# A change to a kernel

A Trainium2 kernel in raw Bass. Each change is traced through the code before it is run; then its result is given, and at the end why.

## The inputs

The reference program's inputs, by name, type and shape:

~~~text
L0_attn_in_features: float32 [32, 256, 128]
L0_attn_Wq: float32 [128, 128]
L0_attn_Wk: float32 [128, 128]
L0_attn_Wv: float32 [128, 128]
L0_attn_Wo: float32 [128, 128]
L0_ffn_integration_weight: float32 [128]
L0_ffn_mu: float32 [128]
L0_ffn_router_w1: float32 [128, 32]
L0_ffn_router_b1: float32 [32]
L0_ffn_router_w2: float32 [32, 8]
L0_ffn_router_b2: float32 [8]
L0_ffn_halt_w1: float32 [128, 32]
L0_ffn_halt_b1: float32 [32]
L0_ffn_halt_w2: float32 [32, 1]
L0_ffn_halt_b2: float32 [1]
L0_ffn_expert_w1: float32 [8, 256, 64]
L0_ffn_expert_b1: float32 [8, 64]
L0_ffn_expert_w2: float32 [8, 64, 384]
L0_ffn_expert_b2: float32 [8, 384]
L0_ffn_shared_w1: float32 [256, 64]
L0_ffn_shared_b1: float32 [64]
L0_ffn_shared_w2: float32 [64, 384]
L0_ffn_shared_b2: float32 [384]
L0_ffn_shared_weight: float32 []
L0_ffn_refine_w1: float32 [128, 256]
L0_ffn_refine_b1: float32 [256]
L0_ffn_refine_w2: float32 [256, 128]
L0_ffn_refine_b2: float32 [128]
L1_attn_time_maa_x: float32 [1, 1, 128]
L1_attn_time_maa_rg: float32 [1, 1, 128]
L1_attn_time_maa_wa: float32 [1, 1, 128]
L1_attn_time_maa_k: float32 [1, 1, 128]
L1_attn_time_maa_v: float32 [1, 1, 128]
L1_attn_time_maa_w1: float32 [128, 128]
L1_attn_time_maa_w2: float32 [4, 32, 128]
L1_attn_time_decay: float32 [1, 1, 128]
L1_attn_time_decay_w1: float32 [128, 64]
L1_attn_time_decay_w2: float32 [64, 128]
L1_attn_time_faaaa: float32 [1, 1, 2, 64]
L1_attn_time_aaaaa: float32 [1, 1, 128]
L1_attn_time_aaa_w1: float32 [128, 16]
L1_attn_time_aaa_w2: float32 [16, 128]
L1_attn_time_kkk_w1: float32 [128, 16]
L1_attn_time_kkk_w2: float32 [16, 128]
L1_attn_gate_w1: float32 [128, 128]
L1_attn_gate_w2: float32 [128, 128]
L1_attn_ma_w1: float32 [128, 16]
L1_attn_ma_w2: float32 [16, 128]
L1_attn_time_misc_a: float32 [1, 1, 128]
L1_attn_mk_w1: float32 [128, 16]
L1_attn_mk_w2: float32 [16, 128]
L1_attn_time_misc_k: float32 [1, 1, 128]
L1_attn_w_receptance: float32 [128, 128]
L1_attn_w_key: float32 [128, 128]
L1_attn_w_value: float32 [128, 128]
L1_attn_w_output: float32 [128, 128]
L1_attn_ln_w: float32 [128]
L1_attn_ln_b: float32 [128]
L1_ffn_conf_w: float32 [8, 128]
L1_ffn_conf_b: float32 [8]
L1_ffn_gate_w: float32 [8, 512, 128]
L1_ffn_up_w: float32 [8, 512, 128]
L1_ffn_down_w: float32 [8, 128, 512]
L1_ffn_wealth: float32 [8]
~~~

## The kernel

This version passes the check below. Parts that the changes do not touch are left out, as marked.

~~~python
from contextlib import ExitStack
from itertools import islice
import numpy as np
import concourse.bass as bass
from concourse import mybir
F32 = mybir.dt.float32
F32R = mybir.dt.float32r
BF16 = mybir.dt.bfloat16
U32 = mybir.dt.uint32
ALU = mybir.AluOpType
ACT = mybir.ActivationFunctionType
AX = mybir.AxisListType
B, T, D = 32, 256, 128
NT = B * T
# ... lines 15 to 26 left out
        self.e, self.at = e, {}
    def wait_ge(self, signal=None, *event):
        if signal is not None and not isinstance(self.e, Counting):
            n = signal.count[event]
            if n > self.at.get(signal.sem.name, 0):
                self.e.wait_ge(signal.sem, n)
                self.at[signal.sem.name] = n
class Counting:
    def then_inc(self, *a):
        return self
# ... lines 37 to 45 left out
        self.ids, self.n, self.at, self.before, self.given = list(ids), 0, {}, {}, {}
        self.held = {}
    def take(self, *use):
        i = self.ids[self.n % len(self.ids)]
        self.n += 1
        self.at[use], self.before[use] = i, self.held.get(i)
        self.held[i] = use
        return i
    def give(self, use, signal, *event):
        self.given[use] = (signal, *event)
    def free(self, *use):
        old = self.before[use]
        return self.given.get(old, ()) if old is not None else ()
# ... lines 59 to 64 left out
        self.ps = ctx.enter_context(nc.psum_tensor("ps", [128, 8, 512], F32))[:, :, :]
        self.xT = ctx.enter_context(nc.sbuf_tensor("xT", [128, NT], F32))[:, :]
        self.loaded = self.new_signal("weights", 16)
        self.ended = self.new_signal("stage_end")
    def new_signal(self, name, step=1):
        s = Signal(self.ctx.enter_context(self.nc.semaphore(f"s_{name}")), step)
        self.signals.append(s)
        return s
# ... lines 73 to 81 left out
        def sb(shape, dt=F32):
            self.n_tiles += 1
            t = stack.enter_context(self.nc.sbuf_tensor(f"t{self.n_tiles}", list(shape), dt))
            return t[tuple(slice(None) for _ in shape)]
# ... lines 86 to 88 left out
        out, at = {}, 0
# ... lines 90 to 134 left out
def stage_a(c):
    ps, xT = c.ps, c.xT
    mem = ExitStack()
    sb = c.tiles(mem)
# ... lines 139 to 141 left out
    xin = sb([128, 2, 8, 128])
# ... lines 143 to 149 left out
    xn = sb([128, 512])
    xh, xl = sb([128, 2, 512], F32R), sb([128, 2, 512], F32R)
    rl, on = sb([128, 256]), sb([128, 2, 256])
    xc, sq = sb([128, 2, 512]), sb([128, 2, 512])
    mem.close()
    x_src = c.aps["x"].rearrange("(g t p) d -> g p t d", t=8, p=128)
    x_in = [c.new_signal(f"x_in{i}", 16) for i in range(2)]
# ... lines 157 to 164 left out
    misc = c.banks([4, 5])
# ... lines 166 to 180 left out
    def pe(pe):
# ... lines 182 to 266 left out
        def pv(b, g):
# ... lines 268 to 271 left out
            for a0, a1, t in ((0, 256, 0), (256, 384, 1)):
# ... lines 273 to 276 left out
                for i in range(4):
                    p = (8 * b + 2 * g + i // 2) % SLOTS
                    m = pe.e.matmul(ps[32 * i:32 * i + 32, 6 + b % 2, 256:256 + a1 - a0], w["ones"][:, 32 * g:32 * g + 32],
                                    pt[:, p, i % 2, a0:a1], start=False, stop=(g == 3 and t == 1),
                                    skip_group_check=True)
# ... lines 282 to 294 left out
    def act(act):
# ... lines 296 to 303 left out
        def prep(u, s):
# ... lines 305 to 321 left out
            elif 3 <= s <= 10:
# ... lines 323 to 329 left out
                if n == "wk":
                    act.e.activation(tr[:, s % 2, :], ps[:, k, :], ACT.Identity,
                                     bias=w["kones"]).then_inc(*f_act(u, n, g))
# ... lines 333 to 345 left out
        def p2(b, j):
# ... lines 347 to 351 left out
            act.e.activation(pt[:, p, :, :], ps[:, k:k + 2, 0:384], ACT.Exp,
                             scale=float(8 ** -0.5)).then_inc(*prob(b, j))
# ... lines 354 to 360 left out
        dve.e.tensor_copy(identb, w["ident"])
# ... lines 362 to 386 left out
                dve.e.tensor_tensor(xn, xc[:, z, :], sq[:, z, :], ALU.mult).then_inc(*f_dve(u, "xn"))
# ... lines 388 to 459 left out
def pack_a(x):
    p = basics()
    wo = x["L0_attn_Wo"].T.reshape(4, 4, 8, 128).transpose(1, 0, 2, 3).reshape(128, 128)
    p.update(wq=by_head(x["L0_attn_Wq"].T), wk=by_head(x["L0_attn_Wk"].T), wv=x["L0_attn_Wv"].T, wo=wo,
             ones=np.tile(np.kron(np.eye(4, dtype=np.float32), np.ones((1, 8), np.float32)).reshape(1, 128), (128, 1)))
# ... lines 465 to 471 left out
def top_two(dve, done, sc, desc, r, tmp, wide=(128, 64, 8)):
    m1, m2, cand = tmp[:, :, 0:1], tmp[:, :, 1:2], tmp[:, :, 8:16]
    at, rest = tmp[:, :, 2:3], tmp[:, :, 16:24]
    wide = list(wide)
    dbc = desc.rearrange("p (a e) -> p a e", a=1).broadcast_to(wide)
    def one(i, src, mx, oh):
        dve.e.tensor_reduce(mx, src, AX.X, ALU.max).then_inc(*done(i, "max"))
        dve.wait_ge(done, i, "max")
        dve.e.tensor_tensor(cand, src, mx.broadcast_to(wide), ALU.is_equal).then_inc(*done(i, "eq"))
        dve.wait_ge(done, i, "eq")
        dve.e.tensor_tensor(cand, cand, dbc, ALU.mult).then_inc(*done(i, "rank"))
        dve.wait_ge(done, i, "rank")
        dve.e.tensor_reduce(at, cand, AX.X, ALU.max).then_inc(*done(i, "first"))
        dve.wait_ge(done, i, "first")
        dve.e.tensor_tensor(oh, cand, at.broadcast_to(wide), ALU.is_equal).then_inc(*done(i, "hot"))
        dve.wait_ge(done, i, "hot")
    one(0, sc, m1, r[:, :, 0:8])
    dve.e.tensor_scalar(rest, r[:, :, 0:8], NEG, None, ALU.mult).then_inc(*done("neg"))
    dve.wait_ge(done, "neg")
    dve.e.tensor_tensor(rest, rest, sc, ALU.add).then_inc(*done("rest"))
    dve.wait_ge(done, "rest")
    one(1, rest, m2, r[:, :, 8:16])
    dve.e.tensor_tensor(tmp[:, :, 3:4], m2, m1, ALU.subtract).then_inc(*done("diff"))
# ... lines 495 to 501 left out
class Norms:
    def __init__(self, c, name, w, xc, sq, misc, out):
# ... lines 504 to 542 stand in the diff
    for t in range(0, 16, 2):
        for it in range(2):
# ... lines 545 to 555 left out
def stage_b(c):
    ps, xT = c.ps, c.xT
    mem = ExitStack()
    sb = c.tiles(mem)
# ... lines 560 to 564 left out
    w2h = sb([128, 4])
    w1 = sb([128, 608], F32R), sb([128, 608], F32R)
# ... lines 567 to 573 stand in the diff
    hm = sb([128, 2, 4, 512])
    L, U, G = sb([128, 3, 512]), sb([128, 3, 512]), sb([128, 3, 512])
# ... lines 576 to 583 left out
    pre = c.banks([0, 1, 2, 3])
    misc = c.banks([6, 7])
    trio = c.banks([0, 3])
    norms = Norms(c, "b_ln", w, xc, sq, pre, xf)
    w_hi, w_const = c.new_signal("b_w_hi"), c.new_signal("b_w_const")
    ones = c.new_signal("b_ones")
    route, r_act, chosen = c.new_signal("b_route"), c.new_signal("b_route_act"), c.new_signal("b_chosen")
# ... lines 591 to 597 left out
        sp.wait_ge(c.ended, "A")
        sp.e.dma_start(wbuf, c.aps["wB"]).then_inc(*c.loaded("B"))
# ... lines 600 to 608 stand in the diff
            pe.wait_ge(norms.unit, t, "xn")
            pe.wait_ge(*pre.free("route", t))
            pe.e.matmul(ps[0:32, k, :], w["rw1"], xf[:, t * 512:(t + 1) * 512],
                        start=True, stop=True).then_inc(*route(t, "h"))
            pe.wait_ge(r_act, t)
            pe.wait_ge(ones, "hr")
            for j in range(4):
                m = pe.e.matmul(ps[:, 7, (4 * t + j) * 8:(4 * t + j) * 8 + 8], hr[0:33, z, j * 128:(j + 1) * 128],
                                w["rw2"], start=(t == 0 and j == 0), stop=True, skip_group_check=True)
            m.then_inc(*route(t, "logit"))
        pe.wait_ge(chosen, "weights")
        def start(t, _):
# ... lines 621 to 623 left out
            for j in range(4):
                m = pe.e.transpose(ps[0:18, k, j * 128:(j + 1) * 128], r[:, 4 * t + j, :], w["ident"])
# ... lines 626 to 632 left out
        def hidden(t, it):
            z = t % 2
            for mt in range(5):
                M = 128 if mt < 4 else 96
# ... lines 637 to 644 left out
                else:
                    pe.wait_ge(upd, t, 0, "x")
                    pe.e.matmul(ps[0:M, k, :], w["w1x"][:, cs], vx[:, z, 0, :], start=True, stop=False,
                                skip_group_check=True)
                    pe.wait_ge(upd, t, 0, "v")
                    m = pe.e.matmul(ps[0:M, k, :], w["w1v"][:, cs], vx[:, z, 1, :], start=False, stop=True,
                                    skip_group_check=True)
# ... lines 652 to 665 left out
        def three(t, it, part):
# ... lines 667 to 669 left out
            pe.wait_ge(ones, "h")
# ... lines 671 to 704 left out
    def act(act):
        act.wait_ge(c.ended, "A")
# ... lines 707 to 715 stand in the diff
            k = pre.at.get(("route", t), 0)
            act.wait_ge(route, t, "h")
            if t >= 2:
                act.wait_ge(route, t - 2, "logit")
            act.e.activation(hr[0:32, t % 2, :], ps[0:32, k, :], ACT.Gelu, bias=w["rb1"]).then_inc(*r_act(t))
            pre.give(("route", t), r_act, t)
        act.e.preload_act_table_set(NLE)
        act.wait_ge(chosen, "diff")
        act.e.activation(tmp[:, :, 4:5], tmp[:, :, 3:4], ACT.Exp).then_inc(*r_act("exp"))
        act.wait_ge(chosen, "weights")
        def start(t, _):
            if t >= 2:
                act.wait_ge(hid, t - 2, 0, 4)
            act.wait_ge(norms.unit, t, "xn")
            act.e.activation(xr[0][:, t % 2, :], xf[:, t * 512:(t + 1) * 512], ACT.Copy).then_inc(*x_hi(t))
        def hidden(t, it):
            z = t % 2
            for mt in range(5):
                M = 128 if mt < 4 else 96
# ... lines 735 to 740 left out
                act.e.activation(h[0:M, z, mt, :], ps[0:M, k, :], ACT.Gelu,
                                 bias=w["b1"][0:M, mt:mt + 1]).then_inc(*gelu(t, it, mt))
# ... lines 743 to 750 left out
            act.e.activation(th[:, z, :], ps[:, k, :], ACT.Tanh, bias=hb2h, scale=0.5).then_inc(*halt(t, it))
            misc.give(("halt", t, it), halt, t, it)
        def control(t, it):
            act.e.preload_act_table_set(NLE)
            act.wait_ge(upd, t, it, "min")
            act.e.activation(L, L, ACT.Exp).then_inc(*gate(t, it, "exp"))
            act.wait_ge(gate, t, it, "exp")
            act.e.activation(L, L, ACT.Ln, bias=w["one"]).then_inc(*gate(t, it, "ln"))
            act.e.preload_act_table_set(GELU)
            old = before_b(t, it)
            if it:
# ... lines 762 to 765 left out
                act.e.activation(U, ps[:, k:k + 3, :], ACT.Tanh, scale=0.5).then_inc(*gate(t, it, "a"))
# ... lines 767 to 771 left out
            act.e.activation(G, ps[:, k:k + 3, :], ACT.Tanh, scale=0.5).then_inc(*gate(t, it, "g"))
            trio.give(("three", t, it, 2), gate, t, it, "g")
        def refine(t, _):
            for mt in range(2):
# ... lines 776 to 778 left out
                act.e.activation(h[:, t % 2, mt, :], ps[:, k, :], ACT.Gelu,
                                 bias=w["rfb1"][:, mt:mt + 1]).then_inc(*fine_a(t, mt))
# ... lines 781 to 784 left out
    def dve(dve):
# ... lines 786 to 788 left out
        dve.e.tensor_tensor(w1[1], w["w1x"], w1[0].bitcast(F32), ALU.subtract).then_inc(*w_const("w1"))
        for s, (hi, lo) in enumerate(b2):
            own = w["rows"][:, s:s + 1]
            dve.e.tensor_scalar(hi, w["b2"], own, None, ALU.mult).then_inc(*w_const("b2hi", s))
# ... lines 793 to 803 stand in the diff
        dve.e.tensor_scalar(w2h[:, 0:1], w["hb2"], 0.5, None, ALU.mult).then_inc(*w_const("hb"))
# ... lines 805 to 811 left out
        dve.e.tensor_copy(sc, ps[:, 7, :].rearrange("p (t k) -> p t k", k=8)).then_inc(*chosen("sc"))
        dve.wait_ge(chosen, "sc")
        top_two(dve, chosen, sc, w["desc"], r, tmp)
        two_weights(dve, chosen, r_act, r, tmp)
# ... lines 816 to 962 left out
    p.update(rw1=f("router_w1"), rb1=col(f("router_b1")),
             rw2=np.concatenate([f("router_w2"), f("router_b2")[None]], 0),
             desc=np.tile(np.arange(8, 0, -1, dtype=np.float32), (128, 1)))
# ... lines 966 to 1007 left out
    at = [0]
# ... lines 1009 to 1046 left out
def stage_c(c):
    ps, xT = c.ps, c.xT
    mem = ExitStack()
    sb = c.tiles(mem)
    w, wbuf = c.weights("C", sb)
    xc, sq = sb([128, 2, 512]), sb([128, 2, 512])
# ... lines 1053 to 1073 left out
    pairs, misc = c.banks([0, 2]), c.banks([4, 5, 6, 7])
# ... lines 1075 to 1101 left out
    def pe(pe):
# ... lines 1103 to 1149 left out
        def chunk(k, s):
# ... lines 1151 to 1153 left out
            if s <= 2:
# ... lines 1155 to 1157 left out
                for n in range(2):
# ... lines 1159 to 1161 left out
                    for j in range(2):
                        lhs = LB[:, li, j, cols] if li < 4 else (bR2[:, z, cols] if j == 0 else kB[:, z, cols])
                        m = pe.e.matmul(ps[:, b + n, j * 256:j * 256 + 256], lhs, rhs, start=(j == 0), stop=(j == 1),
                                        skip_group_check=True)
# ... lines 1166 to 1172 left out
            elif s == 4:
# ... lines 1174 to 1176 left out
                for h in range(2):
                    pe.e.matmul(ps[:, b, h * 128:h * 128 + 128], mtv[:, h, 0, :], w["ident"], start=(h == 0), stop=True,
                                skip_group_check=True)
# ... lines 1180 to 1183 left out
            elif s <= 9:
# ... lines 1185 to 1197 left out
                if n < 4:
                    b = misc.take("sq", k, n)
                    pe.wait_ge(*misc.free("sq", k, n))
                    for h in range(2):
                        m = pe.e.matmul(ps[:, b, h * 256:h * 256 + 128], xx[h], xt[h], start=(h == 0), stop=True,
                                        skip_group_check=True)
# ... lines 1204 to 1480 left out
                dve.e.tensor_tensor(xc[:, z, :], xT[:, u * 512:u * 512 + 512], bank("mean"),
                                    ALU.subtract).then_inc(*e_dve(u, "xc"))
# ... lines 1483 to 1487 left out
                dve.e.tensor_tensor(P[0], xc[:, z, :], sq[:, z, :], ALU.mult).then_inc(*e_dve(u, "xn"))
# ... lines 1489 to 1520 left out
                dve.e.tensor_scalar(P[1], P[1], -1.0, -0.5, ALU.mult, ALU.add).then_inc(*e_dve(u, "sp"))
# ... lines 1522 to 1651 left out
                    dve.e.tensor_copy(cur, N[:, z, 0, :, :]).then_inc(*s_dve(u, "S", 0))
# ... lines 1653 to 1666 left out
                    dve.e.tensor_tensor(nxt, nxt, by(ps[:, k, 0:128], 64), ALU.add).then_inc(*s_dve(u, "S", ck))
# ... lines 1668 to 1749 left out
def pack_c(x):
# ... lines 1751 to 1753 left out
    blk = np.kron(np.eye(2, dtype=np.float32), np.ones((64, 64), np.float32))
    p["one"] = np.ones((128, 1), np.float32)
# ... lines 1756 to 1770 left out
    p.update(wr=f("w_receptance").T, wk=f("w_key").T, wv=f("w_value").T, wo=f("w_output").T,
             gw1=f("gate_w1"), gw2=f("gate_w2"), lnw=col(f("ln_w")), lnb=col(f("ln_b")),
             gneps=np.full((128, 1), 0.00064, np.float32), k10ln2=np.full((128, 1), 10 * np.log(2), np.float32))
# ... lines 1774 to 1777 left out
    p["kw2"] = np.concatenate([f("time_kkk_w2"), z(16, 128), f("mk_w2")], 0)
    return stack(p, LAYOUT["C"])
# ... lines 1780 to 1786 stand in the diff
    raw, out = sb([128, 2, 1536]), sb([128, 2, 3072], F32R)
    empty = sb([128, ROW])
# ... lines 1789 to 1794 left out
    c.xS = c.nc.dram_tensor("sorted", (ROWS_D, ROW), F32, kind="Internal").ap()
    c.yS = c.nc.dram_tensor("answers", (2 * NT, D), F32, kind="Internal").ap()
    dst = c.wS.rearrange("(e p) n -> e p n", p=128)
    rows = c.xS.rearrange("(n p k) c -> n p k c", n=4, p=128)
    def sp(sp):
        sp.wait_ge(blank, "row")
        for n in range(4):
            sp.e.dma_start(rows[n], empty.rearrange("p (k c) -> p k c", k=1)
                           .broadcast_to([128, ROWS_D // 512, ROW])).then_inc(*c.emptied(n))
# ... lines 1804 to 1812 left out
    def pool(pool):
        pool.e.memset(empty, 0.0).then_inc(*blank("zero"))
        pool.wait_ge(blank, "zero")
        pool.e.memset(empty[:, 128:129].bitcast(U32), NOWHERE).then_inc(*blank("row"))
        for e in range(8):
# ... lines 1818 to 1823 left out
            pool.e.tensor_tensor(out[:, z, 1536:3072], raw[:, z, :], out[:, z, 0:1536].bitcast(F32),
                                 ALU.subtract).then_inc(*lo(e))
# ... lines 1826 to 1831 left out
def steps_d():
    later = []
    yield "tile", 0, 0
    for i in range(TILES):
        for h in range(4):
            yield "unit", i, h
# ... lines 1838 to 1840 left out
            if h == 1 and i + 1 < TILES:
# ... lines 1842 to 1846 left out
    yield "back", TILES - 1, 0
def stage_d(c):
    ps, xT = c.ps, c.xT
    mem = ExitStack()
    sb = c.tiles(mem)
    w, wbuf = c.weights("D", sb)
    table = sb([128, 2, TILES], mybir.dt.int32)
# ... lines 1854 to 1860 stand in the diff
    slot, part = sb1([128, 8, 16]), sb1([128, 16, 8])
    dest = sb1([128, 2, 64])
    index = sb1([128, 2, 64], U32)
    tb = sb1([128, 6, TILES])
    te = sb1([128, 4, 8])
# ... lines 1866 to 1872 stand in the diff
    yT, yr = sb([128, 2, 512]), sb([128, 2, 4, 128])
    mem.close()
    pre, turn = c.banks([2, 3, 4, 5]), c.banks([6, 7])
    gb, ub, acc, misc = c.banks([2, 3]), c.banks([4, 5]), c.banks([0, 1]), c.banks([6, 7])
    norms = Norms(c, "d_ln", w, xc1, sq, pre, xn)
    route, r_act = c.new_signal("d_route"), c.new_signal("d_route_act")
    chosen = [c.new_signal(f"d_chosen{i}") for i in range(4)]
    turned, row1, row2 = c.new_signal("d_turned"), c.new_signal("d_row1"), c.new_signal("d_row2")
# ... lines 1881 to 1887 stand in the diff
    h_hi, h_lo_dve, h_lo_pool = c.new_signal("d_h_hi"), c.new_signal("d_h_lo_dve"), c.new_signal("d_h_lo_pool")
    downed, y_act, y_pe, y_dve = (c.new_signal(f"d_y_{n}") for n in ("down", "act", "pe", "dve"))
    y_out = [c.new_signal(f"d_y_out{i}", 16) for i in range(2)]
    c.answered = y_out
# ... lines 1892 to 1895 left out
    def sp(sp):
# ... lines 1897 to 1899 left out
        for bt in range(2, 4):
            sp.wait_ge(scattered[bt % 2], bt)
# ... lines 1902 to 1911 stand in the diff
    def pe(pe):
# ... lines 1913 to 1923 stand in the diff
            pe.wait_ge(*turn.free(t))
            if t >= 2:
                pe.wait_ge(row1, t - 2)
            for j in range(4):
# ... lines 1928 to 1947 stand in the diff
        pe.wait_ge(*pre.free("total"))
        pe.e.matmul(ps[:, k, 0:8], w["ones"], run, start=True, stop=True).then_inc(*rank("total"))
# ... lines 1950 to 1959 stand in the diff
            parts = lambda n: [wts[:, z, lo + 512 * n + 128 * h:lo + 512 * n + 128 * h + 128] for lo in (0, 1536)]
            kg = gb.take("g", i, h)
            pe.wait_ge(x_lo, i)
            pe.wait_ge(w_in[z], i)
            pe.wait_ge(*gb.free("g", i, h))
            mm3(pe, ps[:, kg, :], parts(0), [a[:, z, :] for a in xr]).then_inc(*gate(i, h))
            ku = ub.take("u", i, h)
            pe.wait_ge(*ub.free("u", i, h))
            mm3(pe, ps[:, ku, :], parts(1), [a[:, z, :] for a in xr]).then_inc(*up(i, h))
# ... lines 1969 to 1978 left out
        def back(i, _):
# ... lines 1980 to 1982 left out
            for s in range(4):
                m = pe.e.transpose(ps[:, k, s * 128:s * 128 + 128], yT[:, i % 2, s * 128:s * 128 + 128], w["ident"])
            m.then_inc(*y_pe(i))
        do = dict(tile=tile, unit=unit, down=down, back=back)
        for step, i, h in steps_d():
            do[step](i, h)
    def act(act):
# ... lines 1990 to 1992 left out
        def row(t):
            bt, j, k = t // 4, t % 4 * 4, turn.at.get((t,), 0)
            act.wait_ge(turned, t)
            if bt >= 2:
                act.wait_ge(scattered[bt % 2], bt - 2)
            act.e.activation(rows[0][:, bt % 2, j:j + 4, 0:128], ps[:, k, :].rearrange("p (j n) -> p j n", n=128),
                             ACT.Copy).then_inc(*row1(t))
# ... lines 2000 to 2022 stand in the diff
        def tile(i, _):
# ... lines 2024 to 2028 left out
        def unit(i, h):
            n, kg = 4 * i + h, gb.at.get(("g", i, h), 0)
            act.wait_ge(gate, i, h)
            if n >= 4:
                h_low(act, *unit_at(n - 4))
            act.e.activation(sg[:, n % 4, :], ps[:, kg, :], ACT.Silu).then_inc(*silu(i, h))
            gb.give(("g", i, h), silu, i, h)
            act.wait_ge(prod, i, h)
            if n >= 3:
                act.wait_ge(downed, *unit_at(n - 3))
            act.e.activation(hhr[0][:, n % 3, :], sg[:, n % 4, :], ACT.Copy).then_inc(*h_hi(i, h))
# ... lines 2040 to 2047 left out
        do = dict(tile=tile, unit=unit, down=down)
# ... lines 2049 to 2051 left out
    def dve(dve):
# ... lines 2053 to 2055 left out
        def row(t):
            bt, j, k = t // 4, t % 4 * 4, turn.at.get((t,), 0)
            dve.wait_ge(row1, t)
            dve.e.tensor_copy(rows[1][:, bt % 2, j:j + 4, 0:128],
                              ps[:, k, :].rearrange("p (j n) -> p j n", n=128)).then_inc(*row2(t))
            turn.give((t,), row2, t)
        def choose(bt):
            bs, done = slice(16 * bt, 16 * bt + 16), chosen[bt]
            sb, rb = sc[:, bs, :], r[:, bs, :]
            dve.wait_ge(r_act, "sc", bt)
            dve.e.tensor_scalar(sb, sb, 1.0, None, ALU.add).then_inc(*done("sc1"))
            dve.wait_ge(done, "sc1")
            dve.e.reciprocal(sb, sb).then_inc(*done("sc2"))
            dve.wait_ge(done, "sc2")
            dve.e.tensor_tensor(sb, sb, w["wealth"].rearrange("p (a e) -> p a e", a=1).broadcast_to(wide),
                                ALU.mult).then_inc(*done("sc"))
            dve.wait_ge(done, "sc")
            top_two(dve, done, sb, w["desc"], rb, tmp[:, bs, :], wide)
            dve.e.tensor_tensor(many, rb[:, :, 0:8].rearrange("p j e -> p e j"),
                                rb[:, :, 8:16].rearrange("p j e -> p e j"), ALU.add).then_inc(*ranked(bt, "many"))
            flat = lambda v: v.rearrange("p e j -> p (e j)")
            before = prior[:, bt % 2, :, :]
            dve.wait_ge(ranked, bt, "many")
            dve.e.tensor_tensor_scan(flat(upto), w["reset"], flat(many), 0.0, ALU.mult,
                                     ALU.add).then_inc(*ranked(bt, "upto"))
            dve.wait_ge(ranked, bt, "upto")
            if bt >= 2:
                dve.wait_ge(rank, bt - 2)
            m = dve.e.tensor_tensor(flat(before), flat(upto), flat(many), ALU.subtract)
            if bt:
                m.then_inc(*ranked(bt, "own"))
                dve.wait_ge(ranked, bt, "own")
                m = dve.e.tensor_tensor(before, before, run.rearrange("p (e j) -> p e j", j=1)
                                        .broadcast_to([128, 8, 16]), ALU.add)
            m.then_inc(*ranked(bt, "prior"))
            if bt:
                dve.wait_ge(ranked, bt, "prior")
                dve.e.tensor_tensor(run, run, upto[:, :, 15], ALU.add).then_inc(*ranked(bt, "run"))
            else:
                dve.e.tensor_copy(run, upto[:, :, 15]).then_inc(*ranked(bt, "run"))
        def place(bt):
            bs, done = slice(16 * bt, 16 * bt + 16), chosen[bt]
# ... lines 2098 to 2105 stand in the diff
                dve.wait_ge(scattered[bt % 2], bt - 2)
            for k in range(2):
                dve.e.tensor_tensor(part, rb[:, :, 8 * k:8 * k + 8], slot.rearrange("p e j -> p j e"),
                                    ALU.mult).then_inc(*ranked(bt, "part", k))
                dve.wait_ge(ranked, bt, "part", k)
                dve.e.tensor_reduce(dest[:, k, bs], part, AX.X, ALU.add).then_inc(*ranked(bt, "dest", k))
                dve.wait_ge(ranked, bt, "dest", k)
                dve.e.tensor_copy(index[:, k, bs], dest[:, k, bs])
                dve.e.tensor_copy(rows[k][:, bt % 2, :, 128].bitcast(U32),
# ... lines 2115 to 2131 stand in the diff
        need, last = te[:, 0, :], te[:, 1, :]
        owner, start, spare = tb[:, 0, :], tb[:, 1, :], tb[:, 2, :]
        tiles = lambda v: v.rearrange("p (a e) -> p a e", a=1).broadcast_to([128, TILES, 8])
        dve.wait_ge(rank, "total")
        dve.e.tensor_scalar(need, ps[:, k, 0:8], 255.5, 1.0 / SLOTS_D, ALU.add, ALU.mult).then_inc(*tabled("n1"))
# ... lines 2137 to 2141 left out
        dve.e.tensor_tensor_scan(last, w["ones"][:, 0:8], need, 0.0, ALU.mult, ALU.add).then_inc(*tabled("last"))
        dve.wait_ge(tabled, "last")
        dve.e.tensor_tensor(cmp[:, 0, :, :], w["count"].rearrange("p (i a) -> p i a", a=1)
                            .broadcast_to([128, TILES, 8]), tiles(last), ALU.is_ge).then_inc(*tabled("past"))
# ... lines 2146 to 2151 left out
        dve.e.scalar_tensor_tensor(out=start, in0=start, scalar=-float(SLOTS_D), in1=w["count512"], op0=ALU.mult,
                                   op1=ALU.add).then_inc(*tabled("within"))
        dve.wait_ge(tabled, "within")
        dve.e.scalar_tensor_tensor(out=start, in0=owner, scalar=float(AREA), in1=start, op0=ALU.mult,
                                   op1=ALU.add).then_inc(*tabled("row"))
# ... lines 2157 to 2161 left out
        for bt in range(2, 4):
            dve.wait_ge(scattered[bt % 2], bt)
        def tile(i, _):
# ... lines 2165 to 2168 left out
            dve.e.tensor_tensor(xr[1][:, i % 2, :], ps[:, k, :], xr[0][:, i % 2, :].bitcast(F32),
                                ALU.subtract).then_inc(*x_lo(i))
            misc.give(("x", i), x_lo, i)
        def unit(i, h):
            n, ku = 4 * i + h, ub.at.get(("u", i, h), 0)
            sgn = sg[:, n % 4, :]
            dve.wait_ge(up, i, h)
            dve.wait_ge(silu, i, h)
            dve.e.tensor_tensor(sgn, sgn, ps[:, ku, :], ALU.mult).then_inc(*prod(i, h))
            ub.give(("u", i, h), prod, i, h)
            if h != 1:
                dve.wait_ge(h_hi, i, h)
                if n >= 3:
                    dve.wait_ge(downed, *unit_at(n - 3))
                dve.e.tensor_tensor(hhr[1][:, n % 3, :], sgn, hhr[0][:, n % 3, :].bitcast(F32),
                                    ALU.subtract).then_inc(*h_lo_dve(i, h))
        def back(i, _):
            k = misc.at.get(("y", i), 0)
            dve.wait_ge(y_pe, i)
# ... lines 2188 to 2194 stand in the diff
            if step in do:
                do[step](i, h)
        dve.wait_ge(y_out[(TILES - 2) % 2], TILES - 2)
        dve.wait_ge(y_out[(TILES - 1) % 2], TILES - 1)
        dve.e.tensor_copy(table[:, 0, :], table[:, 0, :]).then_inc(*c.ended("D"))
    def pool(pool):
        pool.wait_ge(c.ended, "C")
        def scatter(bt):
            pool.wait_ge(ranked, bt, "index")
# ... lines 2204 to 2206 left out
            for j in range(16):
                for k in range(2):
                    to = bass.IndirectOffsetOnAxis(index[:, k, 16 * bt + j:16 * bt + j + 1], 0)
                    sig = scattered[bt % 2](bt, j, k) if (j, k) != (15, 1) else scattered[bt % 2](bt)
                    pool.e.indirect_dma_start(c.xS, to, rows[k][:, bt % 2, j, :], None).then_inc(*sig)
        for bt in range(4):
            scatter(bt)
        pool.wait_ge(tabled, "table")
        for bt in range(2, 4):
            pool.wait_ge(scattered[bt % 2], bt)
        def unit(i, h):
            n = 4 * i + h
            if h == 1:
                pool.wait_ge(h_hi, i, h)
                if n >= 3:
                    pool.wait_ge(downed, *unit_at(n - 3))
                pool.e.tensor_tensor(hhr[1][:, n % 3, :], sg[:, n % 4, :], hhr[0][:, n % 3, :].bitcast(F32),
                                     ALU.subtract).then_inc(*h_lo_pool(i, h))
# ... lines 2225 to 2231 stand in the diff
        do = dict(unit=unit, back=back)
        for step, i, h in steps_d():
# ... lines 2234 to 2236 left out
def pack_d(x):
# ... lines 2238 to 2241 left out
    place = np.arange(2)[None, :, None] * NT + np.arange(64)[None, None, :] * 128 + i[:, None, None]
    p.update(cw=f("conf_w").T, cbias=f("conf_b")[None], ones=np.ones((128, 128), np.float32),
             wealth=rows(f("wealth")), desc=rows(np.arange(8, 0, -1)),
             before=(i[:, None] < i[None, :]).astype(np.float32), reset=rows(i % 16 != 0), base=rows(i // 16 * AREA),
             count=rows(np.arange(TILES)), count512=rows(np.arange(TILES) * SLOTS_D),
             place=place.reshape(128, 128).astype(np.uint32).view(np.float32))
# ... lines 2248 to 2253 left out
LAYOUT["O"] = [("ident", 128, 128)]
def write_out(c):
    ps, xT = c.ps, c.xT
    mem = ExitStack()
    sb = c.tiles(mem)
# ... lines 2259 to 2263 left out
    misc = c.banks([2, 3, 4, 5, 6, 7])
    turned, first, second = c.new_signal("o_turned"), c.new_signal("o_first"), c.new_signal("o_second")
    sent = [c.new_signal(f"o_sent{i}", 16) for i in range(2)]
    y_in = [c.new_signal(f"o_y_in{i}", 16) for i in range(3)]
    def pe(pe):
        pe.wait_ge(c.ended, "D")
        pe.wait_ge(c.loaded, "O")
        for g in range(8):
            for h in range(2):
                k = misc.take(g, h)
                pe.wait_ge(*misc.free(g, h))
                for j in range(4):
                    c0 = (g * 8 + h * 4 + j) * 128
                    m = pe.e.transpose(ps[:, k, j * 128:(j + 1) * 128], xT[:, c0:c0 + 128], w["ident"])
                m.then_inc(*turned(g, h))
    def act(act):
        act.wait_ge(c.ended, "D")
    def dve(dve):
        dve.wait_ge(c.ended, "D")
        for g in range(8):
            dve.wait_ge(y_in[g % 3], g)
            if g >= 2:
                dve.wait_ge(sent[g % 2], g - 2)
            for h in range(2):
                k, to = misc.at.get((g, h), 0), ob[:, g % 2, 4 * h:4 * h + 4, :]
                dve.wait_ge(turned, g, h)
                dve.e.tensor_tensor(to, ps[:, k, :].rearrange("p (t d) -> p t d", t=4),
                                    ya[:, g % 3, 0, 4 * h:4 * h + 4, :], ALU.add).then_inc(*first(g, h))
                misc.give((g, h), first, g, h)
            for h in range(2):
                to = ob[:, g % 2, 4 * h:4 * h + 4, :]
                dve.wait_ge(first, g, h)
                dve.e.tensor_tensor(to, to, ya[:, g % 3, 1, 4 * h:4 * h + 4, :], ALU.add).then_inc(*second(g, h))
# ... lines 2297 to 2395 left out
~~~

## The check

Each version is built for the chip and then run in the instruction-level simulator with its race detector on. The run must end, and the outputs must be finite and agree with the reference within bounds. A version can fail by a data race, a semaphore race, a deadlock, NaN or inf, wrong values, a read of memory that it has not written, or a refusal by the build. The simulator fills memory that was never written with NaN and refuses most reads of bytes that still belong to an earlier tile.

## Change 1, to the kernel above

~~~diff
--- before.py
+++ after.py
@@ -504,39 +504,46 @@
         self.c, self.w, self.xc, self.sq, self.misc, self.out = c, w, xc, sq, misc, out
         self.whole = len(out.shape) == 2
         self.stat, self.root, self.unit = (c.new_signal(f"{name}_{n}") for n in ("stat", "root", "unit"))
-    def pe1(self, pe, t):
-        k = self.misc.take("ln1", t)
-        pe.wait_ge(*self.misc.free("ln1", t))
-        pe.e.matmul(self.c.ps[:, k, :], self.w["mean"], self.c.xT[:, t * 512:t * 512 + 512],
-                    start=True, stop=True).then_inc(*self.stat(t, "mean"))
-    def pe2(self, pe, t):
-        k = self.misc.take("ln2", t)
-        pe.wait_ge(self.root, t, "sq")
-        pe.wait_ge(*self.misc.free("ln2", t))
-        pe.e.matmul(self.c.ps[:, k, :], self.w["mean"], self.sq[:, t % 2, :],
-                    start=True, stop=True).then_inc(*self.stat(t, "var"))
-    def act1(self, act, t):
-        act.wait_ge(self.unit, t, "xc")
-        act.e.activation(self.sq[:, t % 2, :], self.xc[:, t % 2, :], ACT.Square).then_inc(*self.root(t, "sq"))
-    def act2(self, act, t):
-        k, sq = self.misc.at.get(("ln2", t), 0), self.sq[:, t % 2, :]
-        act.wait_ge(self.stat, t, "var")
-        act.e.activation(sq, self.c.ps[:, k, :], ACT.Ln, bias=self.w["eps"]).then_inc(*self.root(t, "ln"))
-        self.misc.give(("ln2", t), self.root, t, "ln")
-        act.wait_ge(self.root, t, "ln")
-        act.e.activation(sq, sq, ACT.Exp, scale=-0.5).then_inc(*self.root(t, "rs"))
-    def dve1(self, dve, t):
-        k = self.misc.at.get(("ln1", t), 0)
-        dve.wait_ge(self.stat, t, "mean")
-        if t >= 2:
-            dve.wait_ge(self.unit, t - 2, "xn")
-        dve.e.tensor_tensor(self.xc[:, t % 2, :], self.c.xT[:, t * 512:t * 512 + 512], self.c.ps[:, k, :],
-                            ALU.subtract).then_inc(*self.unit(t, "xc"))
-        self.misc.give(("ln1", t), self.unit, t, "xc")
-    def dve2(self, dve, t):
-        dve.wait_ge(self.root, t, "rs")
-        out = self.out[:, t * 512:t * 512 + 512] if self.whole else self.out[:, t % 3, :]
-        dve.e.tensor_tensor(out, self.xc[:, t % 2, :], self.sq[:, t % 2, :], ALU.mult).then_inc(*self.unit(t, "xn"))
+    def pe(self, pe, n):
+        if n < 16:
+            k = self.misc.take("ln1", n)
+            pe.wait_ge(*self.misc.free("ln1", n))
+            pe.e.matmul(self.c.ps[:, k, :], self.w["mean"], self.c.xT[:, n * 512:n * 512 + 512],
+                        start=True, stop=True).then_inc(*self.stat(n, "mean"))
+        if 0 <= n - 1 < 16:
+            t = n - 1
+            k = self.misc.take("ln2", t)
+            pe.wait_ge(self.root, t, "sq")
+            pe.wait_ge(*self.misc.free("ln2", t))
+            pe.e.matmul(self.c.ps[:, k, :], self.w["mean"], self.sq[:, t % 3, :],
+                        start=True, stop=True).then_inc(*self.stat(t, "var"))
+    def act(self, act, n):
+        if n < 16:
+            act.wait_ge(self.unit, n, "xc")
+            act.e.activation(self.sq[:, n % 3, :], self.xc[:, n % 3, :], ACT.Square).then_inc(*self.root(n, "sq"))
+        if 0 <= n - 1 < 16:
+            t = n - 1
+            k, sq = self.misc.at.get(("ln2", t), 0), self.sq[:, t % 3, :]
+            act.wait_ge(self.stat, t, "var")
+            act.e.activation(sq, self.c.ps[:, k, :], ACT.Ln, bias=self.w["eps"]).then_inc(*self.root(t, "ln"))
+            self.misc.give(("ln2", t), self.root, t, "ln")
+            act.wait_ge(self.root, t, "ln")
+            act.e.activation(sq, sq, ACT.Exp, scale=-0.5).then_inc(*self.root(t, "rs"))
+    def dve(self, dve, n):
+        if 0 <= n - 2 < 16:
+            t = n - 2
+            out = self.out[:, t * 512:t * 512 + 512] if self.whole else self.out[:, t % 3, :]
+            dve.wait_ge(self.root, t, "rs")
+            dve.e.tensor_tensor(out, self.xc[:, t % 3, :], self.sq[:, t % 3, :],
+                                ALU.mult).then_inc(*self.unit(t, "xn"))
+        if n < 16:
+            k = self.misc.at.get(("ln1", n), 0)
+            dve.wait_ge(self.stat, n, "mean")
+            if n >= 3:
+                dve.wait_ge(self.unit, n - 3, "xn")
+            dve.e.tensor_tensor(self.xc[:, n % 3, :], self.c.xT[:, n * 512:n * 512 + 512], self.c.ps[:, k, :],
+                                ALU.subtract).then_inc(*self.unit(n, "xc"))
+            self.misc.give(("ln1", n), self.unit, n, "xc")
 def steps_b():
     yield "start", 0, 0
     yield "start", 1, 0
@@ -567,7 +574,7 @@
     b2 = [(sb([16, 384], F32R), sb([16, 384], F32R)) for _ in range(2)]
     early = ExitStack()
     sb1 = c.tiles(early)
-    xc, sq = sb1([128, 2, 512]), sb1([128, 2, 512])
+    xc, sq = sb1([128, 3, 512]), sb1([128, 3, 512])
     sc, tmp = sb1([128, 64, 8]), sb1([128, 64, 24])
     early.close()
     h = sb([128, 2, 5, 512])
@@ -600,9 +607,8 @@
     def pe(pe):
         pe.wait_ge(c.ended, "A")
         pe.wait_ge(c.loaded, "B")
-        for t in range(16):
-            norms.pe1(pe, t)
-            norms.pe2(pe, t)
+        for n in range(17):
+            norms.pe(pe, n)
         for t in range(16):
             z = t % 2
             k = pre.take("route", t)
@@ -707,9 +713,8 @@
         act.wait_ge(c.loaded, "B")
         act.e.activation(w1[0], w["w1x"], ACT.Copy).then_inc(*w_hi("w1"))
         act.e.preload_act_table_set(NLE)
-        for t in range(16):
-            norms.act1(act, t)
-            norms.act2(act, t)
+        for n in range(17):
+            norms.act(act, n)
         act.e.activation(w2h[:, 1:2], w["sw"], ACT.Exp, scale=-1.0).then_inc(*w_hi("sw"))
         act.e.preload_act_table_set(GELU)
         for t in range(16):
@@ -793,11 +798,8 @@
             dve.wait_ge(w_const, "b2hi", s)
             dve.e.scalar_tensor_tensor(out=lo, in0=w["b2"], scalar=own, in1=hi.bitcast(F32), op0=ALU.mult,
                                        op1=ALU.subtract).then_inc(*w_const(*(("b2",) if s else ("b2lo",))))
-        for t in range(16):
-            norms.dve1(dve, t)
-            if t:
-                norms.dve2(dve, t - 1)
-        norms.dve2(dve, 15)
+        for n in range(18):
+            norms.dve(dve, n)
         dve.e.tensor_copy(selb.rearrange("p (i n) -> p i n", n=64),
                           w["ident"][0:16, 0:16].rearrange("p (i n) -> p i n", n=1)
                           .broadcast_to([16, 16, 64])).then_inc(*w_const("sel"))
@@ -1780,7 +1782,7 @@
 LAYOUT["D"] = [("mean", 128, 128), ("ident", 128, 128), ("eps", 128, 1), ("cw", 128, 8), ("cbias", 1, 8), ("ones", 128, 128),
                ("wealth", 128, 8), ("desc", 128, 8), ("before", 128, 128), ("reset", 128, 128), ("base", 128, 128),
                ("count", 128, 39), ("count512", 128, 39), ("place", 128, 128)]
-ROW, AREA, SLOTS_D, TILES = 130, 8192, 512, 39
+ROW, AREA, SLOTS_D, TILES, DEEP = 130, 8192, 512, 39, 6
 ROWS_D = 8 * AREA + TILES * SLOTS_D
 NOWHERE = 0x7F000000
 def prepare(c, sb):
@@ -1854,7 +1856,7 @@
     early = ExitStack()
     sb1 = c.tiles(early)
     r, sc, tmp = sb1([128, 64, 18]), sb1([128, 64, 8]), sb1([128, 64, 24])
-    xc1, sq, xn = sb1([128, 2, 512]), sb1([128, 2, 512]), sb1([128, 3, 512])
+    xc1, sq, xn = sb1([128, 3, 512]), sb1([128, 3, 512]), sb1([128, 3, 512])
     rows = [sb1([128, 2, 16, ROW]) for _ in range(2)]
     many, upto, prior = sb1([128, 8, 16]), sb1([128, 8, 16]), sb1([128, 2, 8, 16])
     run = sb1([128, 8])
@@ -1866,7 +1868,7 @@
     cmp = sb1([128, 2, TILES, 8])
     early.close()
     wts = sb([128, 2, 3072], F32R)
-    xin = sb([128, 3, 4, ROW])
+    xin = sb([128, DEEP, 4, ROW])
     xr = sb([128, 2, 512], F32R), sb([128, 2, 512], F32R)
     sg = sb([128, 4, 512])
     hhr = sb([128, 3, 512], F32R), sb([128, 3, 512], F32R)
@@ -1881,7 +1883,7 @@
     rank, ranked = c.new_signal("d_rank"), c.new_signal("d_ranked")
     scattered = [c.new_signal(f"d_scattered{i}", 16) for i in range(2)]
     tabled = c.new_signal("d_tabled")
-    x_in = [c.new_signal(f"d_x_in{i}", 16) for i in range(3)]
+    x_in = [c.new_signal(f"d_x_in{i}", 16) for i in range(DEEP)]
     w_in = [c.new_signal(f"d_w_in{i}", 16) for i in range(2)]
     x_pe, x_hi, x_lo = c.new_signal("d_x_pe"), c.new_signal("d_x_hi"), c.new_signal("d_x_lo")
     gate, up, silu, prod = (c.new_signal(f"d_{n}") for n in ("gate", "up", "silu", "prod"))
@@ -1902,10 +1904,10 @@
         for i in range(TILES):
             first = sp.e.value_load(table[0:1, 0, i:i + 1], min_val=0, max_val=ROWS_D - SLOTS_D)
             own = sp.e.value_load(table[0:1, 1, i:i + 1], min_val=0, max_val=896)
-            if i >= 3:
-                sp.wait_ge(y_out[(i - 3) % 2], i - 3)
-            sp.e.dma_start(xin[:, i % 3, :, :], c.xS[bass.ds(first, SLOTS_D), :].rearrange("(s p) n -> p s n", p=128)
-                           ).then_inc(*x_in[i % 3](i))
+            if i >= DEEP:
+                sp.wait_ge(y_out[(i - DEEP) % 2], i - DEEP)
+            sp.e.dma_start(xin[:, i % DEEP, :, :], c.xS[bass.ds(first, SLOTS_D), :].rearrange("(s p) n -> p s n", p=128)
+                           ).then_inc(*x_in[i % DEEP](i))
             if i >= 2:
                 sp.wait_ge(downed, i - 2, 3)
             sp.e.dma_start(wts[:, i % 2, :].bitcast(F32), c.wS[bass.ds(own, 128), :]).then_inc(*w_in[i % 2](i))
@@ -1913,11 +1915,15 @@
         pe.wait_ge(c.ended, "C")
         pe.wait_ge(c.loaded, "D")
         def router(t):
+            bt = t // 4
             pe.wait_ge(norms.unit, t, "xn")
+            if t >= 8:
+                pe.wait_ge(r_act, "sc", bt - 2)
             for j in range(4 * t, 4 * t + 4):
-                pe.e.matmul(ps[:, 0, j * 8:j * 8 + 8], xn[:, t % 3, (j % 4) * 128:(j % 4) * 128 + 128], w["cw"],
-                            start=(j == 0), stop=False, skip_group_check=True)
-                m = pe.e.matmul(ps[:, 0, j * 8:j * 8 + 8], w["ones"][0:1, :], w["cbias"],
+                out = ps[:, bt % 2, j % 16 * 8:j % 16 * 8 + 8]
+                pe.e.matmul(out, xn[:, t % 3, (j % 4) * 128:(j % 4) * 128 + 128], w["cw"],
+                            start=(j % 16 == 0), stop=False, skip_group_check=True)
+                m = pe.e.matmul(out, w["ones"][0:1, :], w["cbias"],
                                 start=False, stop=True, skip_group_check=True)
             m.then_inc(*route(t))
             k = turn.take(t)
@@ -1928,20 +1934,20 @@
                 m = pe.e.transpose(ps[:, k, j * 128:j * 128 + 128], xn[:, t % 3, j * 128:j * 128 + 128], w["ident"])
             m.then_inc(*turned(t))
         def ranks(bt):
-            out = ps[:, 1, bt * 128:bt * 128 + 128]
+            k = pre.take("rank", bt)
+            out = ps[:, k, 0:128]
             pe.wait_ge(ranked, bt, "prior")
-            pe.e.matmul(out, w["before"], many.rearrange("p e j -> p (e j)"), start=(bt == 0), stop=False,
+            pe.wait_ge(*pre.free("rank", bt))
+            pe.e.matmul(out, w["before"], many.rearrange("p e j -> p (e j)"), start=True, stop=False,
                         skip_group_check=True)
             pe.e.matmul(out, w["ones"], prior[:, bt % 2, :, :].rearrange("p e j -> p (e j)"), start=False, stop=True,
                         skip_group_check=True).then_inc(*rank(bt))
-        for t in range(16):
-            norms.pe1(pe, t)
-            if t:
-                router(t - 1)
-            norms.pe2(pe, t)
-            if t % 4 == 2 and t > 4:
-                ranks(t // 4 - 1)
-        router(15)
+        for n in range(19):
+            norms.pe(pe, n)
+            if n >= 3:
+                router(n - 3)
+            if n > 7 and n % 4 == 0:
+                ranks(n // 4 - 2)
         ranks(3)
         pe.wait_ge(ranked, 3, "run")
         k = pre.take("total")
@@ -1950,10 +1956,10 @@
         pe.wait_ge(tabled, "table")
         def tile(i, _):
             k = misc.take("x", i)
-            pe.wait_ge(x_in[i % 3], i)
+            pe.wait_ge(x_in[i % DEEP], i)
             pe.wait_ge(*misc.free("x", i))
             for s in range(4):
-                m = pe.e.transpose(ps[:, k, s * 128:s * 128 + 128], xin[:, i % 3, s, 0:128], w["ident"])
+                m = pe.e.transpose(ps[:, k, s * 128:s * 128 + 128], xin[:, i % DEEP, s, 0:128], w["ident"])
             m.then_inc(*x_pe(i))
         def unit(i, h):
             z, cs = i % 2, slice(128 * h, 128 * h + 128)
@@ -2000,23 +2006,20 @@
         def route_exp(bt):
             act.wait_ge(route, 4 * bt + 3)
             act.e.activation(sc[:, 16 * bt:16 * bt + 16, :],
-                             ps[:, 0, bt * 128:bt * 128 + 128].rearrange("p (t k) -> p t k", k=8), ACT.Exp,
+                             ps[:, bt % 2, 0:128].rearrange("p (t k) -> p t k", k=8), ACT.Exp,
                              scale=-1.0).then_inc(*r_act("sc", bt))
         def weight_exp(bt):
             bs = slice(16 * bt, 16 * bt + 16)
             act.wait_ge(chosen[bt], "diff")
             act.e.activation(tmp[:, bs, 4:5], tmp[:, bs, 3:4], ACT.Exp).then_inc(*r_act("exp", bt))
-        for t in range(16):
-            norms.act1(act, t)
-            if t:
-                row(t - 1)
-            if t % 4 == 0 and t:
-                route_exp(t // 4 - 1)
-            norms.act2(act, t)
-            if t % 4 == 1 and t > 1:
-                weight_exp(t // 4 - 1)
-        row(15)
-        route_exp(3)
+        for n in range(19):
+            norms.act(act, n)
+            if n >= 3:
+                row(n - 3)
+            if n >= 6 and n % 4 == 2:
+                route_exp(n // 4 - 1)
+            if n >= 7 and n % 4 == 3:
+                weight_exp(n // 4 - 1)
         weight_exp(3)
         act.e.preload_act_table_set(SILU)
         act.wait_ge(tabled, "table")
@@ -2098,8 +2101,9 @@
             rb = r[:, bs, :]
             two_weights(dve, done, r_act, rb, tmp[:, bs, :], ("exp", bt))
             dve.wait_ge(rank, bt)
-            dve.e.tensor_tensor(slot, ps[:, 1, bt * 128:bt * 128 + 128].rearrange("p (e j) -> p e j", j=16),
+            dve.e.tensor_tensor(slot, ps[:, pre.at.get(("rank", bt), 0), 0:128].rearrange("p (e j) -> p e j", j=16),
                                 w["base"].rearrange("p (e j) -> p e j", j=16), ALU.add).then_inc(*ranked(bt, "slot"))
+            pre.give(("rank", bt), ranked, bt, "slot")
             dve.wait_ge(ranked, bt, "slot")
             dve.wait_ge(done, "weights")
             if bt >= 2:
@@ -2115,17 +2119,14 @@
                                   w["place"][:, k * 64 + 16 * bt:k * 64 + 16 * bt + 16].bitcast(U32))
                 m = dve.e.tensor_copy(rows[k][:, bt % 2, :, 129], rb[:, :, 16 + k])
             m.then_inc(*ranked(bt, "index"))
-        for t in range(16):
-            norms.dve1(dve, t)
-            if t:
-                norms.dve2(dve, t - 1)
-                row(t - 1)
-            if t % 4 == 1 and t > 1:
-                choose(t // 4 - 1)
-            if t % 4 == 2 and t > 2:
-                place(t // 4 - 1)
-        norms.dve2(dve, 15)
-        row(15)
+        for n in range(19):
+            norms.dve(dve, n)
+            if n >= 3:
+                row(n - 3)
+            if n >= 7 and n % 4 == 3:
+                choose(n // 4 - 1)
+            if n >= 8 and n % 4 == 0:
+                place(n // 4 - 2)
         choose(3)
         place(3)
         k = pre.at.get(("total",), 0)
@@ -2188,7 +2189,7 @@
             if i >= 2:
                 dve.wait_ge(y_out[i % 2], i - 2)
             dve.e.tensor_tensor(yr[:, i % 2, :, :], ps[:, k, :].rearrange("p (s n) -> p s n", n=128),
-                                xin[:, i % 3, :, 129:130].broadcast_to([128, 4, 128]), ALU.mult).then_inc(*y_dve(i))
+                                xin[:, i % DEEP, :, 129:130].broadcast_to([128, 4, 128]), ALU.mult).then_inc(*y_dve(i))
             misc.give(("y", i), y_dve, i)
         do = dict(tile=tile, unit=unit, back=back)
         for step, i, h in steps_d():
@@ -2225,7 +2226,7 @@
         def back(i, _):
             pool.wait_ge(y_dve, i)
             for s in range(4):
-                to = bass.IndirectOffsetOnAxis(xin[:, i % 3, s, 128:129].bitcast(U32), 0)
+                to = bass.IndirectOffsetOnAxis(xin[:, i % DEEP, s, 128:129].bitcast(U32), 0)
                 sig = y_out[i % 2](i, s) if s < 3 else y_out[i % 2](i)
                 pool.e.indirect_dma_start(c.yS, to, yr[:, i % 2, s, :], None, bounds_check=2 * NT - 1,
                                           oob_is_err=False).then_inc(*sig)
~~~

### Trace

1. The diff, hunk by hunk.
- `Norms`: pe1/pe2/act1/act2/dve1/dve2 become `pe`, `act`, `dve` skewed by n, with `xc`/`sq` indexed `% 3` and signals stat, root, unit.
- Stage B: `xc, sq` get 3 slots; loops are 17, 17 and 18 trips.
- `DEEP = 6`. Stage D: `xc1, sq` get 3 slots, `xin` 6 slots, `x_in` 6 semaphores.
- SP, PE `tile`, DVE `back` and Pool `back` use `% DEEP`.
- `router`: logits in bank `bt % 2`, columns 0:128, with a wait on `r_act`.
- `ranks`: bank from `pre`, `start=True`. `route_exp` and `place` read the new banks.
- The D loops run 19 trips, with router, row, choose, place, ranks and exps shifted.

2. Norm loop limits. PE does mean(n) for n 0..15 and var(n-1) for n 1..16, so 17 trips suffice. ACT is the same. DVE does xn(n-2) for n 2..17, so 18 trips in B and 19 in D cover t=15. In D, `router(n - 3)` and `row(n - 3)` run n 3..18, giving t 0..15. Each tile is done once.

3. Could the skew deadlock? n=0: mean(0), xc(0), Square(0). n=1: mean(1), xc(1), Square(1); PE var(0) waits sq(0); ACT does Ln/Exp(0). n=2: DVE first waits rs(0), given by ACT trip 1, which needs only mean(1), xc(1) and var(0). n=9: DVE waits rs(7) from ACT trip 8, then mean(9). n=17: rs(15) comes from ACT trip 16. Every wait points to an earlier trip or an earlier place in the same trip.

4. Is an `xc` or `sq` slot overwritten early? xc(n) replaces xc(n-3) after `dve.wait_ge(self.unit, n - 3, "xn")`; xn(n-3) waited rs(n-3), which follows Square on ACT. Square(n) replaces sq(n-3), read by PE var, ACT Exp and DVE xn. It waits unit(n,"xc"), which carries xn(n-3), and ACT itself waited var. All readers are covered.

5. Is `xn[:, t % 3]` in D overwritten while the router reads it? DVE trip n writes xn(n-2) over xn(n-5) with no direct PE wait. At trip n-1 DVE ran row(n-4), waiting row1(n-4), which ACT gave after turned(n-4). The Trainium skill's tensor engine page says matmuls complete in program order, so router(n-5) is done. For n=5: row(1) implies turned(1), and xn(0) is free. The line `dve.wait_ge(row1, t)` closes this.

6. `pre` in D, banks 2..5. ln1(0) has take index 0; from trip 1 on ln1(n) has take index 2n-1 and ln2(n-1) 2n until trip 8; rank(0) is index 17, bank 3, after index 13, ln1(7), released by xc(7). ln2(9) is index 21 and waits slot(0), which DVE gives at trip 8 while PE is at trip 10. rank(1) is index 26, after ln1(11). ln2(13), index 30, waits slot(1), given at trip 12. rank(2) is 34, rank(3) 35, total 36 (bank 2), after ln2(14). Each predecessor has a `give`, including the new `pre.give(("rank", bt), ranked, bt, "slot")`. No cycle forms.

7. Batch schedule. `route_exp`: n=6,10,14,18 give bt 0..3, each needing route(4bt+3), which PE issues at the same trip. `choose`: n=7,11,15, then 3. `weight_exp`: n=7,11,15, then 3. `ranks` and `place`: n=8,12,16 give 0..2, then 3. At n=7 ACT stalls on chosen "diff"; DVE reaches choose(0) after row(4), whose row1(4) precedes `weight_exp`. At n=8 PE reaches ranks(0) after router(5), whose xn(5) came at DVE trip 7; place(0) then gets its rank. The tail chains choose(3), then exp(3) and ranks(3), then place(3).

8. Is `many` rewritten under ranks? place(bt), which waits `rank, bt`, stands before choose(bt+1): 8 before 11, 12 before 15, 16 before the tail. `prior` keeps its rank(bt-2) wait. Both hold.

9. Banks 0 and 1. Batch 0 writes bank 0, batch 1 bank 1, batch 2 bank 0 again. Router(8) waits sc(0) and router(12) waits sc(1), issued by ACT at trips 6 and 10, before PE trips 11 and 15. ACT reads bank 0 while PE writes bank 1, so the bank × quadrant collision named on the Trainium skill's PSUM page is absent. The first matmul with `start=(j % 16 == 0)` clears the bank's bits; later column groups overwrite, then the bias matmul adds. `ranks` now owns its bank with `start=True`, and its second matmul accumulates on set bits. Values are right.

10. `rows`: ACT row(8), trip 11, waits scattered(0), which needs index(0) from DVE trip 8; row(12), trip 15, waits scattered(1), from trip 12. place(0) follows row(5), so rows 0..3 exist. `turn` needs row2(t-2), from DVE two trips earlier.

11. `xin` with 6 slots. Tile 6 waits y_out[0] for tile 0; tile 38 waits y_out[0] for tile 32. Tile 0's PE, DVE and scatter-offset reads all precede that full count. Could a later scatter of the same parity fill the count? DVE `back(i)` waits y_out(i-2) before y_dve(i), so tile 2 scatters only after tile 0 landed; the count is unambiguous. `x_in[i % 6]` has one DMA in flight. `downed(i-2)` still guards `wts`. All printed `xin` users changed.

12. Overlays. B early: 6144+6144+2048+6144 = 20480 bytes, exactly `h` (2·5·512·4). `h` is written after PE waits chosen "weights", past the last norm, sc and tmp work. D early sums to 72200 bytes; late is 24576+12480+8192+8192+12288+4096+4096 = 73920, growth of 5816 over the old peak of 68104. With `xT` at 32 KiB and about 4 KiB of weights this is far under 208 KiB. The moved late buffers lie over rows, index, tb and cmp; SP waits scattered 2 and 3, PE and ACT wait tabled "table", and DVE made the table itself. SP's own table wait is in left-out lines. Three extra semaphores fit unless the left-out total is near the limit.

13. Phase change: `gb`, `ub` and `acc` reuse banks 0..5 with fresh pools; PE waits tabled "table", after slot(3), total and sc(3) were read. No collision follows.

14. Weighing: no fault was found. The riskiest new access is DVE writing `xn[:, t % 3, :]` with no direct wait on PE, closed by `dve.wait_ge(row1, t)` one trip earlier; next is the wrapped logit bank, closed by `pe.wait_ge(r_act, "sc", bt - 2)`. The forecast is a pass, with small doubt over left-out lines.

Verdict before the run: it passes the check (chance of passing: 88 in 100).

### Result

The version passed the check.

## Why change 1 passed

A near version failed with a data race:

~~~text
PsumBankConflict: PSUM bank conflict (core 0): Activation READ(ps) and the earlier PE WRITE(ps) both use PSUM bank 0, partitions 0-31, and nothing orders them: the earlier instruction is PE instruction #13943 and engine Activation is only synchronized with PE instructions through #13933.
Prior Instruction I-17319 :  PE Matmult out=[dt.float32@ps_set+152:[[4096, 128], [1, 8]]] in=[dt.float32@t101_set+265:[[1007, 1], [1, 8]], dt.float32@t101_set+273:[[1007, 1], [1, 128]]] start_tensor_calc=False stop_tensor_calc=True tile_size=(32, 128) tile_position=(0, 0)  update:S[s_d_route]++1
[cut]
~~~

From that version to this one:

~~~diff
--- before.py
+++ after.py
@@ -1916,9 +1916,13 @@
         pe.wait_ge(c.loaded, "D")
         def router(t):
+            bt = t // 4
             pe.wait_ge(norms.unit, t, "xn")
+            if t >= 8:
+                pe.wait_ge(r_act, "sc", bt - 2)
             for j in range(4 * t, 4 * t + 4):
-                pe.e.matmul(ps[:, 0, j * 8:j * 8 + 8], xn[:, t % 3, (j % 4) * 128:(j % 4) * 128 + 128], w["cw"],
-                            start=(j == 0), stop=False, skip_group_check=True)
-                m = pe.e.matmul(ps[:, 0, j * 8:j * 8 + 8], w["ones"][0:1, :], w["cbias"],
+                out = ps[:, bt % 2, j % 16 * 8:j % 16 * 8 + 8]
+                pe.e.matmul(out, xn[:, t % 3, (j % 4) * 128:(j % 4) * 128 + 128], w["cw"],
+                            start=(j % 16 == 0), stop=False, skip_group_check=True)
+                m = pe.e.matmul(out, w["ones"][0:1, :], w["cbias"],
                                 start=False, stop=True, skip_group_check=True)
             m.then_inc(*route(t))
@@ -1931,7 +1935,9 @@
             m.then_inc(*turned(t))
         def ranks(bt):
-            out = ps[:, 1, bt * 128:bt * 128 + 128]
+            k = pre.take("rank", bt)
+            out = ps[:, k, 0:128]
             pe.wait_ge(ranked, bt, "prior")
-            pe.e.matmul(out, w["before"], many.rearrange("p e j -> p (e j)"), start=(bt == 0), stop=False,
+            pe.wait_ge(*pre.free("rank", bt))
+            pe.e.matmul(out, w["before"], many.rearrange("p e j -> p (e j)"), start=True, stop=False,
                         skip_group_check=True)
             pe.e.matmul(out, w["ones"], prior[:, bt % 2, :, :].rearrange("p e j -> p (e j)"), start=False, stop=True,
@@ -2001,5 +2007,5 @@
             act.wait_ge(route, 4 * bt + 3)
             act.e.activation(sc[:, 16 * bt:16 * bt + 16, :],
-                             ps[:, 0, bt * 128:bt * 128 + 128].rearrange("p (t k) -> p t k", k=8), ACT.Exp,
+                             ps[:, bt % 2, 0:128].rearrange("p (t k) -> p t k", k=8), ACT.Exp,
                              scale=-1.0).then_inc(*r_act("sc", bt))
         def weight_exp(bt):
@@ -2096,6 +2102,7 @@
             two_weights(dve, done, r_act, rb, tmp[:, bs, :], ("exp", bt))
             dve.wait_ge(rank, bt)
-            dve.e.tensor_tensor(slot, ps[:, 1, bt * 128:bt * 128 + 128].rearrange("p (e j) -> p e j", j=16),
+            dve.e.tensor_tensor(slot, ps[:, pre.at.get(("rank", bt), 0), 0:128].rearrange("p (e j) -> p e j", j=16),
                                 w["base"].rearrange("p (e j) -> p e j", j=16), ALU.add).then_inc(*ranked(bt, "slot"))
+            pre.give(("rank", bt), ranked, bt, "slot")
             dve.wait_ge(ranked, bt, "slot")
             dve.wait_ge(done, "weights")
~~~

The weakest place is the logit bank. The old loop ran `route_exp(t // 4 - 1)` before `norms.act2(act, t)` on ACT. `router(t)` waits `norms.unit, t, "xn"`, which needs that trip's Exp, so the wait ordered the next batch's logit writes behind ACT's read.

The skew removes this. `route_exp(0)` runs in ACT trip 6, while xn(4), which `router(4)` waits for, needs only the Exp of ACT trip 5. PE trip 7 may therefore write logits while ACT reads batch 0.

The near version kept every logit in bank 0. Its message names a PE write at offset 152 that updates `s_d_route`: that is j = 19, the last bias matmul of `router(4)`. The reader is likely `route_exp(0)`.

Here `out = ps[:, bt % 2, j % 16 * 8:j % 16 * 8 + 8]` sends batch 1 to bank 1, and `route_exp` reads `ps[:, bt % 2, 0:128]`. Reuse of bank 0 by `router(8)` waits `r_act, "sc", bt - 2`. Bank 1 is free for logits because `ranks` now takes a bank from `pre`, returned by `pre.give(("rank", bt), ranked, bt, "slot")`.

The deciding rule, that two engines may not touch one bank and quadrant unordered even at different columns, comes from the message and from the Trainium skill's PSUM page.

The trace in hindsight. The forecast was right. Step 9 decided it, with step 6 for the banks of `ranks`. Step 9 did not say that the skew itself removes the old order between `route_exp` and the next router; the near run shows that. Step 14 ranked `xn` above the logit bank, though the near version failed at the logit bank. Step 12 left the SP's table wait and the semaphore total to left-out lines; the pass settles both for the simulator. A chip run of either version: not run.

To carry over. When a software pipeline is skewed by a trip, find the PSUM reads that were ordered only through a later stage's wait. Check each against the other engine's next write to the same bank, whatever the columns.
